# A change to a kernel

A Trainium2 kernel in raw Bass. Each change is traced through the code before it is run; then its result is given, and at the end why.

## The inputs

From the reference program:

~~~python
kernel_name = 'mk_decoder_postln_d4_seqx_r8_b21d94'
~~~

The reference program's inputs, by name, type and shape:

~~~text
x: float32 [8, 128, 512]
ctx_4096: float32 [8, 128, 512]
mask_BxSxS2_ff0: float32 [8, 128, 128]
L0_attn_wq: float32 [512, 512]
L0_attn_bq: float32 [512]
L0_attn_wk: float32 [512, 512]
L0_attn_bk: float32 [512]
L0_attn_wv: float32 [512, 512]
L0_attn_bv: float32 [512]
L0_attn_wl: float32 [512, 512]
L0_attn_bl: float32 [512]
L0_xattn_Wq: float32 [4096, 512]
L0_xattn_Wk: float32 [1024, 512]
L0_xattn_Wv: float32 [1024, 512]
L0_xattn_Wd: float32 [512, 4096]
L0_ffn_Wq: float32 [64, 512]
L0_ffn_Wr: float32 [48, 64]
L0_ffn_aux_keys: float32 [128, 64]
L0_ffn_aux_values: float32 [128, 512]
L0_ffn_Wvd: float32 [32, 512]
L0_ffn_Wvu: float32 [512, 32]
L0_ffn_Wu1: float32 [128, 512]
L0_ffn_bu1: float32 [128]
L0_ffn_Wu2: float32 [1, 128]
L0_ffn_bu2: float32 [1]
L0_ffn_gate_w1: float32 []
L0_ffn_gate_bias: float32 []
L0_ffn_log_rel: float32 [128]
L1_attn_Wq: float32 [512, 512]
L1_attn_Wk: float32 [512, 128]
L1_attn_Wv: float32 [512, 128]
L1_attn_Wo: float32 [512, 512]
L1_xattn_wq: float32 [512, 4096]
L1_xattn_wk: float32 [512, 1024]
L1_xattn_wv: float32 [512, 1024]
L1_xattn_wo: float32 [4096, 512]
L1_ffn_W_base: float32 [512, 512]
L1_ffn_b_base: float32 [512]
L1_ffn_W_gate: float32 [8, 512]
L1_ffn_W_thr: float32 [1, 512]
L1_ffn_b_thr: float32 [1]
L1_ffn_A: float32 [8, 16, 512]
L1_ffn_B: float32 [8, 512, 16]
L2_attn_Wq: float32 [512, 512]
L2_attn_bq: float32 [512]
L2_attn_Wk: float32 [512, 512]
L2_attn_bk: float32 [512]
L2_attn_Wv: float32 [512, 512]
L2_attn_bv: float32 [512]
L2_attn_Wo: float32 [512, 512]
L2_attn_bo: float32 [512]
L2_ffn_W_base: float32 [512, 512]
L2_ffn_b_base: float32 [512]
L2_ffn_W_router: float32 [8, 512]
L2_ffn_A: float32 [8, 16, 512]
L2_ffn_B: float32 [8, 512, 16]
L3_attn_Wqkv: float32 [512, 384]
L3_attn_bqkv: float32 [384]
L3_attn_Wo: float32 [128, 512]
L3_attn_bo: float32 [512]
L3_xattn_Wq: float32 [1536, 512]
L3_xattn_Wk: float32 [384, 512]
L3_xattn_Wv: float32 [384, 512]
L3_xattn_Wo: float32 [512, 1536]
L3_ffn_W_base: float32 [512, 512]
L3_ffn_b_base: float32 [512]
L3_ffn_W_router: float32 [8, 512]
L3_ffn_A: float32 [8, 16, 512]
L3_ffn_B: float32 [8, 512, 16]
~~~

## The kernel

This version passes the check below. Parts that the changes do not touch are left out, as marked.

~~~python
from contextlib import ExitStack
import numpy as np
import concourse.bass as bass
from concourse import mybir
F32 = mybir.dt.float32
ALU = mybir.AluOpType
ACT = mybir.ActivationFunctionType
AX = mybir.AxisListType
P = 128
B = 8
D = 512
KC = D // P
T = B * P
HALF = T // 2
NEG = -1e30
EPS = 1e-5
class Signal:
    def __init__(self, nc, stack, name, step=1):
        self.sem, self.step = stack.enter_context(nc.semaphore(name)), step
        self.count = self.base = 0
    def __call__(self, n):
        return self.sem, self.base + self.step * n
    def one(self):
        self.count += self.step
        return self.sem, self.step
    def all(self):
        return self.sem, self.count
    def close(self):
        self.base = self.count
def spread(t, n, at=1):
    if at == 1:
        return t.rearrange("p (o m) -> p o m", o=1).broadcast_to((t.shape[0], n, t.shape[1]))
    return t.rearrange("p (m o) -> p m o", o=1).broadcast_to((t.shape[0], t.shape[1], n))
def four(t):
    return t.rearrange("p (a n) -> p a n", a=4)
def rows_of(b):
    return slice(b * P, (b + 1) * P)
def build(nc, dram, out):
    with ExitStack() as stack:
        PE, AC, DV, PO, SP = nc.tensor, nc.scalar, nc.vector, nc.gpsimd, nc.sync
        engines = (PE, AC, DV, PO)
        signals = []
        def signal(name, step=1):
            signals.append(Signal(nc, stack, name, step))
            return signals[-1]
        def sbuf(name, shape, scope=stack):
            return scope.enter_context(nc.sbuf_tensor(name, shape, F32))
# ... lines 48 to 54 stand in the diff
        causal = const[:, P:2 * P]
        cos128, sin128 = const[:, 3 * P:4 * P], const[:, 4 * P:5 * P]
        cos16, sin16 = const[:, 5 * P:6 * P], const[:, 6 * P:7 * P]
        turn16 = const[:, 7 * P:8 * P]
        parity = const[:, 8 * P:8 * P + 2]
        ones = const[:, 8 * P + 2:8 * P + 4]
        eps_row, minus_half_row = const[:, 8 * P + 16:8 * P + 24], const[:, 8 * P + 24:8 * P + 32]
        xT_in, rows_in, ctx_in = signal("xT_in", 16), signal("rows_in", 16), signal("ctx_in", 16)
        weights_in = [signal(f"weights_in{n}", 16) for n in range(2)]
        stored = signal("stored", 16)
        dve_step, pool_step = signal("dve_step"), signal("pool_step")
        moments, rstd, normed, x_turned, xT_here = (signal(n) for n in ("moments", "rstd", "normed", "x_turned", "xT_here"))
        SP.dma_start(const[:, :], dram["const"]).then_inc(*xT_in.one())
        SP.dma_start(xT[:, :, :], dram["xT"]).then_inc(*xT_in.one())
        def then(instruction):
            instruction.then_inc(*dve_step.one())
            DV.wait_ge(*dve_step.all())
        class Arena:
            def __init__(self, stage):
                self.memory, self.here, self.at = arenas[stage % 2], weights_in[stage % 2], 0
            def place(self, rows, cols):
                view = self.memory[0:rows, self.at:self.at + cols]
                self.at += cols
                assert self.at <= self.memory.shape[1]
                return view
            def load(self, name, broadcast=False):
                a = dram[name]
                rows, cols = (P, a.shape[0]) if broadcast else (a.shape[0], int(np.prod(a.shape[1:])))
                view = self.place(rows, cols)
                if broadcast:
                    a = a.rearrange("(o n) -> o n", o=1).broadcast_to((P, cols))
                elif len(a.shape) == 3:
                    view = view.rearrange("p (k n) -> p k n", k=a.shape[1])
# ... lines 88 to 92 left out
        def norm():
# ... lines 94 to 104 left out
            def pool_norm():
                PO.wait_ge(*moments(1))
                PO.tensor_tensor(inverse[:, 0, :], mean_var[:, :, 1], eps_row, ALU.add).then_inc(*pool_step.one())
                PO.wait_ge(*pool_step.all())
                PO.tensor_tensor(inverse[:, 1, :], inverse[:, 0, :], minus_half_row, ALU.pow).then_inc(*rstd.one())
            def pe_norm():
                for b in range(B):
# ... lines 112 to 114 left out
                    for k in range(KC):
                        mm = PE.transpose(psum[b % 2][:, rows_of(k)], x[:, b, rows_of(k)], ident)
                    mm.then_inc(*x_turned.one())
            def act_norm():
                for b in range(B):
                    AC.wait_ge(*x_turned(b + 1))
                    AC.activation(xT[:, :, rows_of(b)], four(psum[b % 2][:, :]), ACT.Copy).then_inc(*xT_here.one())
# ... lines 122 to 129 left out
        CHUNKS = T // CH
        scratch = {n: nc.dram_tensor(f"scratch_{n}", (T * D,), F32, kind="Internal").ap() for n in "qkvo"}
# ... lines 132 to 141 left out
        def load_heads(stage):
            a = Arena(stage)
            v = {n: a.load(f"L0_attn_{n}") for n in ("wq", "wk", "wv", "bq", "bk")}
            v["bv"] = a.load("L0_attn_bv", broadcast=True)
            return v, a.here.all()
        def between_heads(stage, v, here):
            with ExitStack() as scope:
                QK = [sbuf(f"QK{n}_0", [P, T], scope) for n in range(2)]
                Vr = [sbuf(f"Vr{n}_0", [P, D], scope) for n in range(2)]
# ... lines 151 to 154 left out
                E = [sbuf(f"E{n}_s0", [P, 4, P], scope) for n in range(3)]
                small = [sbuf(f"sm{n}_s0", [P, 4], scope) for n in range(3)]
                PT = [sbuf(f"PT{n}_s0", [P, 4, P], scope) for n in range(2)]
                sums = sbuf("sums_s0", [P, 2, 16], scope)
                OT = sbuf("OT_s0", [P, 4, P], scope)
                rows = sbuf("O_rows", [P, B, D], scope)
# ... lines 161 to 165 left out
                units = CHUNKS * 4
                def cols(half):
                    return slice(half * HALF, (half + 1) * HALF)
                def sp_heads():
# ... lines 170 to 174 left out
                    for c in range(2):
                        SP.dma_start(q16[c][HD:HD + 4, :, :], dram["mask_rows"][0]).then_inc(*h_rows.one())
                        SP.dma_start(k16[c][HD:HD + 4, :, :], dram["mask_rows"][1]).then_inc(*h_rows.one())
# ... lines 178 to 198 left out
                    SP.dma_start(rows[:, :, :], scratch["o"].rearrange("(b p d) -> p b d", p=P, d=D)).then_inc(*h_back.one())
# ... lines 200 to 219 left out
                def dve_projections():
                    DV.wait_ge(*here)
                    n = 0
                    for which, bias in enumerate((v["bq"], v["bk"])):
                        for t in range(4):
                            for half in range(2):
# ... lines 226 to 228 left out
                                DV.tensor_scalar(QK[t % 2][:, cols(half)], psum[n % 2][:, :], bias[:, t:t + 1], 1.0 if which else 0.25, ALU.add, ALU.mult).then_inc(*h_biased.one())
# ... lines 230 to 236 left out
                def pool_heads():
# ... lines 238 to 240 left out
                    PO.wait_ge(*h_clear(1))
# ... lines 242 to 246 left out
                def pe_attention():
                    def turn(h):
# ... lines 249 to 251 left out
                        for q in range(4):
                            mm = PE.transpose(psum[7][:, rows_of(q)], OT[:, q, :], ident)
                        mm.then_inc(*h_oturn.one())
                    PE.wait_ge(*h_rows(4))
                    for step in range(units + 5):
                        if step >= 8 and step % 4 == 0:
                            turn((step - 8) // 4)
                        if 2 <= step < units + 2:
# ... lines 260 to 263 left out
                            for j in range(4):
                                mm = PE.transpose(psum[2 + u % 2][:, rows_of(j)], E[u % 3][:, j, :], ident)
                            mm.then_inc(*h_pturn.one())
                        if step < units:
# ... lines 268 to 279 left out
                        if 3 <= step < units + 3:
# ... lines 281 to 287 left out
                            for j in range(4):
                                mm = PE.matmul(psum[4 + h % 2][32 * j:32 * j + 32, rows_of(u % 4)], V32[h % 2][:, 4 * (u % 4) + j, :], PT[u % 2][:, j, :], start=True, stop=True)
                            mm.then_inc(*h_mix.one())
                def act_attention():
                    def ot(h):
# ... lines 293 to 295 left out
                        AC.activation(OT[:, :, :], four(psum[4 + h % 2][:, :]), ACT.Copy).then_inc(*h_ot.one())
# ... lines 297 to 300 left out
                    for step in range(units + 6):
# ... lines 302 to 305 left out
                        if 2 <= step < units + 2 and step % 2 == 0:
# ... lines 307 to 310 left out
                            AC.activation(PT[0][:, :, :], four(psum[2][:, :]), ACT.Copy).then_inc(*h_pt_act.one())
                        if step < units:
# ... lines 313 to 316 left out
                            for j in range(4):
                                ins = AC.activation(E[u % 3][:, j, :], score_bank(u)[:, rows_of(j)], ACT.Exp, bias=small[u % 3][:, j:j + 1], scale=1.0)
                            ins.then_inc(*h_exp.one())
                def dve_attention():
                    def divide(h):
                        bank = psum[7][:, :].rearrange("p (h e) -> p h e", e=32)
# ... lines 323 to 325 left out
                        then(DV.reciprocal(sums[:, h % 2, :], bank[:, :, HD]))
                        DV.tensor_tensor(O[h % 2][:, :, :], bank[:, :, 0:HD], spread(sums[:, h % 2, :], HD, at=2), ALU.mult).then_inc(*h_divided.one())
                    for step in range(units + 5):
                        if step >= 8 and step % 4 == 0:
                            divide((step - 8) // 4)
                        if step < units:
# ... lines 332 to 335 left out
                            DV.tensor_reduce(small[u % 3][:, :], four(score_bank(u)[:, :]), AX.X, ALU.max, negate=True).then_inc(*h_top.one())
                        if 2 <= step < units + 2 and step % 2 == 1:
# ... lines 338 to 340 left out
                                DV.wait_ge(*h_mix(u - 1))
                            DV.tensor_copy(PT[1][:, :, :], four(psum[3][:, :])).then_inc(*h_pt_dve.one())
                def dve_sum():
                    DV.wait_ge(*h_back(1))
                    DV.wait_ge(*rows_in.all())
                    for b in range(B):
                        DV.tensor_tensor(x[:, b, :], x[:, b, :], rows[:, b, :], ALU.add).then_inc(*h_sum.one())
                    DV.wait_ge(*h_sum(B))
                sp_heads()
                pe_projections()
                pe_attention()
                act_attention()
                dve_projections()
                dve_attention()
                dve_sum()
# ... lines 356 to 367 stand in the diff
                SP.wait_ge(*free)
# ... lines 369 to 531 stand in the diff
                dve_cross()
                pool_cross()
            norm()
        SLOTS, BOT, RD, VB = 128, 64, 48, 32
        g_prep, g_prep_mm, g_ones = signal("slots_table_copied"), signal("slots_table_product"), signal("slots_ones_set")
        g_var, g_log = signal("slots_variance"), signal("slots_log_here")
        g_scores, g_hidden, g_turn, g_mix = (signal(f"slots_{n}") for n in ("scored", "hidden", "turned", "mixed"))
        g_exp_in, g_exp, g_et, g_double = signal("slots_exp_input"), signal("slots_exped"), signal("slots_et_here"), signal("slots_doubled")
        g_sum = signal("slots_x_added")
        def load_slots(stage, free):
            SP.wait_ge(*free)
            a = Arena(stage)
            v = {n: a.load(f"L0_ffn_{n}") for n in ("Wq", "WrT", "Wr", "aux_keysT", "aux_valuesT", "WvdT", "WvuT", "Wu1T")}
            v.update({n: a.load(f"L0_ffn_{n}", broadcast=True) for n in ("bu1", "Wu2", "bu2", "gate_w1", "gate_bias", "log_rel")})
            return v, a.here.all()
        def slots(stage, v, here):
            with ExitStack() as scope:
                G = sbuf("G", [P, KC, 2 * SLOTS], scope)
                values = sbuf("slot_values", [SLOTS, D], scope)
# ... lines 551 to 559 left out
                sc, at, rep, sel, E, h, p, g = (sbuf(f"slot_{n}", [P, SLOTS], scope) for n in ("sc", "at", "rep", "sel", "E", "h", "p", "g"))
                ET = sbuf("slot_ET", [SLOTS, P], scope)
                x2 = sbuf("slot_x2", [P, D], scope)
                def pe_slots():
# ... lines 564 to 581 left out
                    for b in range(B):
                        if b:
                            PE.wait_ge(*g_sum(b))
                        for k in range(KC):
                            mm = PE.matmul(psum[0][:, 0:2 * SLOTS], xT[:, k, rows_of(b)], G[:, k, :], start=k == 0, stop=k == KC - 1)
                        mm.then_inc(*g_scores.one())
                        for k in range(KC):
                            mm = PE.matmul(psum[1][:, 0:P], xT[:, k, rows_of(b)], v["Wu1T"][:, k, :], start=k == 0, stop=k == KC - 1)
                        mm.then_inc(*g_hidden.one())
                        PE.wait_ge(*g_exp(4 * b + 1))
                        PE.transpose(psum[2][:, 0:P], E[:, :], ident).then_inc(*g_turn.one())
                        PE.wait_ge(*g_et(b + 1))
                        PE.matmul(psum[3][:, :], ET[:, :], values[:, :], start=True, stop=True).then_inc(*g_mix.one())
                def act_slots():
                    AC.wait_ge(*xT_here.all())
                    AC.wait_ge(*g_var(1))
                    AC.activation(lv[:, :], mv[:, :, 1], ACT.Ln, bias=ones[:, 0:1]).then_inc(*g_log.one())
                    for b in range(B):
# ... lines 600 to 602 left out
                        AC.activation(E[:, :], at[:, :], ACT.Exp, bias=c[:, 16:17], accum_out=c[:, 17:18]).then_inc(*g_exp.one())
# ... lines 604 to 606 left out
                        AC.activation(ET[:, :], psum[2][:, 0:P], ACT.Copy).then_inc(*g_et.one())
                        AC.wait_ge(*g_exp_in(4 * b + 2))
                        AC.activation(g[:, :], p[:, :], ACT.Exp, scale=-2.0 * float(np.sqrt(2.0 / np.pi))).then_inc(*g_exp.one())
                        AC.wait_ge(*g_exp_in(4 * b + 3))
                        AC.activation(c[:, 20:21], c[:, 19:20], ACT.Exp, scale=-1.0).then_inc(*g_exp.one())
                        AC.wait_ge(*g_exp_in(4 * b + 4))
                        AC.activation(c[:, 23:24], c[:, 22:23], ACT.Exp, scale=-1.0).then_inc(*g_exp.one())
                def pool_slots():
                    PO.wait_ge(*xT_here.all())
                    PO.memset(ones_sq[:, :], 1.0).then_inc(*g_ones.one())
                    for b in range(B):
                        if b:
                            PO.wait_ge(*g_sum(b))
                        PO.tensor_tensor(x2[:, :], x[:, b, :], x[:, b, :], ALU.add).then_inc(*g_double.one())
                def dve_slots():
# ... lines 622 to 628 left out
                    DV.tensor_copy(G[:, :, 0:SLOTS], four(psum[1][:, :]))
                    DV.tensor_copy(G[:, :, SLOTS:], four(psum[2][:, :])).then_inc(*g_prep.one())
# ... lines 631 to 641 left out
                    DV.tensor_reduce(c[:, 0:1], lv[:, :], AX.X, ALU.add).then_inc(*g_prep.one())
# ... lines 643 to 649 left out
                    for b in range(B):
# ... lines 651 to 658 left out
                        DV.tensor_reduce(c[:, 16:17], at[:, :], AX.X, ALU.max, negate=True).then_inc(*g_exp_in.one())
# ... lines 660 to 701 left out
        def load_experts(stage, free):
            SP.wait_ge(*free)
            a = Arena(stage)
            layer = {5: "L1", 8: "L2", 11: "L3"}[stage]
# ... lines 706 to 714 left out
        def experts(stage, parts, here):
            with ExitStack() as scope:
# ... lines 717 to 724 left out
                def pe_experts():
                    PE.wait_ge(*xT_here.all())
                    PE.wait_ge(*here)
                    for i in range(B // 2):
# ... lines 729 to 741 left out
                        for c in range(2):
# ... lines 743 to 746 left out
                            PE.transpose(psum[4 + c][:, 0:P], hw[c][:, :, :].rearrange("p e r -> p (e r)"), ident).then_inc(*e_turned.one())
# ... lines 748 to 751 left out
                def act_experts():
                    AC.wait_ge(*xT_here.all())
                    for i in range(B // 2):
# ... lines 755 to 759 left out
                        for c in range(2):
# ... lines 761 to 764 left out
                            AC.activation(hwT[c][:, :], psum[4 + c][:, 0:P], ACT.Copy).then_inc(*e_copied.one())
                def pool_experts():
                    PO.wait_ge(*xT_here.all())
                    PO.wait_ge(*here)
                    for b in range(B):
                        PO.tensor_tensor(x[:, b, :], x[:, b, :], parts["bias"], ALU.add).then_inc(*e_biased.one())
                def dve_experts():
# ... lines 772 to 775 left out
                    for i in range(B // 2):
# ... lines 777 to 812 left out
                        for c in range(2):
# ... lines 814 to 816 left out
                            DV.tensor_tensor(hw[c][:, :, :], psum[c][:, 0:P].rearrange("p (e r) -> p e r", e=E_),
                                             spread(wt[:, c, :], R_, at=2), ALU.mult).then_inc(*e_weighted.one())
# ... lines 819 to 836 left out
        def feature_attention(stage, ctx, here):
            scale = float(P) ** -0.5
            units = B * KC
            with ExitStack() as scope:
                E = [sbuf(f"E_feature{n}", [P, D], scope) for n in range(3)]
                PT = [sbuf(f"PT_feature{c}", [P, KC, D], scope) for c in range(2)]
                small = sbuf("small_feature", [P, 4, units], scope)
# ... lines 844 to 869 left out
                def act_feature():
                    AC.wait_ge(*xT_here.all())
                    for step in range(units + 2):
                        if step >= 2:
# ... lines 874 to 878 left out
                            AC.activation(PT[b % 2][:, :, rows_of(j)], four(psum[4 + u % 2][:, :]), ACT.Copy).then_inc(*f_pt.one())
                        if step < units:
# ... lines 881 to 884 left out
                            AC.activation(E[u % 3][:, :], psum[u % 3][:, :], ACT.Exp, bias=small[:, 1, u:u + 1], scale=scale, accum_out=small[:, 2, u:u + 1]).then_inc(*f_exp.one())
                def dve_feature():
                    DV.wait_ge(*xT_here.all())
                    for step in range(units + 2):
# ... lines 889 to 892 left out
                        if step < units:
# ... lines 894 to 896 left out
                            DV.tensor_scalar(small[:, 1, u:u + 1], small[:, 0, u:u + 1], scale, None, ALU.mult).then_inc(*f_top.one())
                            DV.wait_ge(*f_exp(u + 1))
                            then(DV.reciprocal(small[:, 3, u:u + 1], small[:, 2, u:u + 1]))
                            DV.tensor_scalar(E[u % 3][:, :], E[u % 3][:, :], small[:, 3, u:u + 1], None, ALU.mult).then_inc(*f_prob.one())
# ... lines 901 to 915 left out
        def single_head(stage, v, here):
            scale = float(P) ** -0.5
            with ExitStack() as scope:
                QK = sbuf("QK9", [P, 2, T], scope)
                V = sbuf("V9", [P, B, P], scope)
                E = [sbuf(f"E{n}_9", [P, 4, P], scope) for n in range(2)]
                small = [sbuf(f"sm{n}_9", [P, 4, 4], scope) for n in range(2)]
                PT = [sbuf(f"PT{n}_9", [P, 4, P], scope) for n in range(2)]
                OT = [sbuf(f"OT{n}_9", [P, 4, P], scope) for n in range(2)]
                def pe_single():
# ... lines 926 to 944 left out
                    for u in range(2):
                        bank = psum[6 + u]
# ... lines 947 to 956 left out
                        for j in range(4):
# ... lines 958 to 960 left out
                            PE.matmul(psum[b % 2][:, :], OT[u][:, j, :], v["Wo"], start=True, stop=True).then_inc(*o_out.one())
                def act_single():
# ... lines 963 to 968 left out
                    for u in range(2):
                        AC.wait_ge(*o_turned(u + 1))
                        AC.activation(PT[u][:, :, :], four(psum[6 + u][:, :]), ACT.Copy).then_inc(*o_pt.one())
                        AC.wait_ge(*o_mix(u + 1))
                        AC.activation(OT[u][:, :, :], four(psum[6 + u][:, :]), ACT.Copy).then_inc(*o_ot.one())
                def pool_single():
                    PO.wait_ge(*xT_here.all())
                    PO.wait_ge(*here)
                    for b in range(B):
                        PO.tensor_tensor(x[:, b, :], x[:, b, :], v["bo"], ALU.add).then_inc(*o_biased.one())
                def dve_single():
                    DV.wait_ge(*xT_here.all())
                    DV.wait_ge(*here)
                    for n in range(4):
                        which, half = n // 2, n % 2
                        DV.wait_ge(*o_proj(n + 1))
                        DV.tensor_scalar(QK[:, which, half * HALF:(half + 1) * HALF], psum[n % 2][:, :], v["bqk"][:, which:which + 1], None, ALU.add).then_inc(*o_keyed.one())
                    for half in range(2):
                        DV.wait_ge(*o_vmm(half + 1))
                        DV.tensor_tensor(V[:, 4 * half:4 * half + 4, :], four(psum[2 + half][:, :]), spread(v["bv"], 4), ALU.add).then_inc(*o_v.one())
# ... lines 989 to 1011 left out
        def load_latent(stage, free):
            SP.wait_ge(*free)
            a = Arena(stage)
            views = {}
# ... lines 1016 to 1019 left out
        def latent(stage, views, here):
            wq, wk, wv, wo = (views[n] for n in ("wq", "wk", "wv", "wo"))
            scale = float(H96) ** -0.5
            with ExitStack() as scope:
                QT = sbuf("QT10", [H96, 4, T], scope)
                KT = sbuf("KT10", [H96, B, 2, P], scope)
                V = sbuf("V10", [P, 2, B, H96], scope)
                E = [sbuf(f"E{n}_10", [P, 4, 2 * P], scope) for n in range(3)]
                small = [sbuf(f"sm{n}_10", [P, 4, 4], scope) for n in range(3)]
                PT = sbuf("PT10", [P, 2, 4, P], scope)
                OT = [sbuf(f"OT{n}_10", [H96, 4, P], scope) for n in range(2)]
                jobs = [(KT[:, 4 * half:4 * half + 4, s, :], source, half, wk[:, :, :]) for s, source in ((0, ctxT), (1, xT)) for half in range(2)]
                jobs += [(four(QT[:, h, half * HALF:(half + 1) * HALF]), xT, half, wq[:, :, h * H96:(h + 1) * H96]) for h in range(4) for half in range(2)]
                vjobs = [(s, source, half) for s, source in ((0, ctxT), (1, xT)) for half in range(2)]
                nj = len(jobs) + len(vjobs)
# ... lines 1035 to 1102 left out
                def projected(engine, n, g):
                    if n < len(jobs):
                        dst, source = jobs[n][0], four(psum[6 + n % 2][0:H96, :])
                    else:
                        s, _, half = vjobs[n - len(jobs)]
                        dst, source = V[:, s, 4 * half:4 * half + 4, :], four(psum[6 + n % 2][:, 0:4 * H96])
                    engine.wait_ge(*l_mm(nj * g + n + 1))
                    return dst, source
                def act_latent():
                    AC.wait_ge(*xT_here.all())
                    for g in range(G4):
                        if g:
                            AC.wait_ge(*l_mix(B * g))
                        for n in range(1, nj, 2):
                            dst, source = projected(AC, n, g)
                            AC.activation(dst, source, ACT.Copy).then_inc(*l_odd.one())
                        for step in range(B + 2):
# ... lines 1120 to 1125 left out
                            if step < B:
                                u = B * g + step
                                e, sm = E[u % 3], small[u % 3]
# ... lines 1129 to 1131 left out
                                for j in range(4):
                                    source = psum[2 * (u % 2) + j // 2][:, j % 2 * 256:(j % 2 + 1) * 256]
                                    ins = AC.activation(e[:, j, :], source, ACT.Exp, bias=sm[:, 1, j:j + 1], scale=scale, accum_out=sm[:, 2, j:j + 1])
                                ins.then_inc(*l_exp.one())
                def dve_latent():
                    DV.wait_ge(*xT_here.all())
                    for g in range(G4):
                        if g:
                            DV.wait_ge(*l_mix(B * g))
                        for n in range(0, nj, 2):
                            dst, source = projected(DV, n, g)
                            DV.tensor_copy(dst, source).then_inc(*l_even.one())
                        for step in range(B + 3):
# ... lines 1145 to 1150 left out
                            if step < B:
                                u = B * g + step
                                e, sm = E[u % 3], small[u % 3]
# ... lines 1154 to 1172 left out
                qkv_base, wo_base = l_wqkv_in.count - 48, l_wo_in.count - 16
# ... lines 1174 to 1197 left out
        def small_attention(stage, v, here):
# ... lines 1199 to 1201 left out
            with ExitStack() as scope:
                QT = sbuf(f"QT{stage}", [P, 4, T], scope)
                KT = sbuf(f"KT{stage}", [P, kt, T], scope)
                KTb = [sbuf(f"KTb{c}_{stage}", [P, kt, 2, P], scope) for c in range(2)]
                V = [sbuf(f"V{c}_{stage}", [P, kv, 32], scope) for c in range(2)]
                O = [sbuf(f"O{c}_{stage}", [P, HEADS, HD], scope) for c in range(2)]
                raw = [sbuf(f"raw{n}_{stage}", [P, D], scope) for n in range(2)]
                turned = [sbuf(f"turned{n}_{stage}", [P, D], scope) for n in range(2)]
                S = [sbuf(f"S{n}_s{stage}", [P, 4, P], scope) for n in range(3)]
                E = [sbuf(f"E{n}_s{stage}", [P, 4, P], scope) for n in range(3)]
                small = [sbuf(f"sm{n}_s{stage}", [P, 4], scope) for n in range(3)]
                PT = [sbuf(f"PT{n}_s{stage}", [P, 4, P], scope) for n in range(2)]
                sums = sbuf(f"sums_s{stage}", [P, 2, 16], scope)
                OT = sbuf(f"OT_s{stage}", [P, 4, P], scope)
                jobs = [(dst, weight, bias, t, half) for dst, weight, bias, tiles in ((QT, v["Wq"], v.get("bq"), 4), (KT, v["Wk"], v.get("bk"), kt))
                        for t in range(tiles) for half in range(2)]
                nj = len(jobs)
# ... lines 1219 to 1378 left out
                def dve_attention():
# ... lines 1380 to 1385 left out
                    def value_copy(b):
                        nv = kv * HD
                        product = psum[7][:, 0:nv].rearrange("p (h d) -> p h d", d=HD)
                        DV.wait_ge(*s_vmm(b + 1))
                        if b >= 2:
                            DV.wait_ge(*s_mix(8 * b - 8))
                        if rotary:
                            ins = DV.tensor_copy(V[b % 2][:, :, 0:HD], product)
                        else:
                            ins = DV.tensor_tensor(V[b % 2][:, :, 0:HD], product, v["bv"].rearrange("p (h d) -> p h d", d=HD), ALU.add)
                        ins.then_inc(*s_v.one())
                    def divide(h):
                        b, part = divmod(h, 2)
                        bank = psum[7][:, :].rearrange("p (h e) -> p h e", e=32)
# ... lines 1400 to 1453 left out
        plan = ((load_heads, between_heads), (load_cross, cross), (load_slots, slots), (load_rotary16, small_attention),
# ... lines 1455 to 1460 left out
        for stage, (_, run) in enumerate(plan):
# ... lines 1462 to 1472 left out
def rope(dim, positions):
    f = np.float32
    inv = (f(1.0) / f(10000.0) ** (np.arange(0, dim, 2, dtype=f) / f(dim))).astype(f)
    ang = np.arange(positions, dtype=f)[None, :] * inv[:, None]
    return np.cos(ang).astype(f), np.sin(ang).astype(f)
# ... lines 1478 to 1502 left out
    for layer, stage in (("L1", 5), ("L2", 8), ("L3", 11)):
# ... lines 1504 to 1514 left out
    for layer, names, flip in (("L0", ("Wq", "Wk", "Wv", "Wd"), True), ("L1", ("wq", "wk", "wv", "wo"), False)):
# ... lines 1516 to 1529 left out
    for layer, heads, w in (("L1", [4 * j + t for j, t in places], i["L1_attn_Wo"]),
                            ("L2", [8 * t + j for j, t in places], i["L2_attn_Wo"].T)):
# ... lines 1532 to 1556 left out
def kernel(**inputs):
# ... lines 1558 to 1561 left out
    dram = {k: nc.dram_tensor(f"in_{k}", v.shape, mybir.dt.from_np(v.dtype), kind="ExternalInput").ap() for k, v in arrays.items()}
# ... lines 1563 to 1566 left out
~~~

## The check

Each version is built for the chip and then run in the instruction-level simulator with its race detector on. The run must end, and the outputs must be finite and agree with the reference within bounds. A version can fail by a data race, a semaphore race, a deadlock, NaN or inf, wrong values, a read of memory that it has not written, or a refusal by the build. The simulator fills memory that was never written with NaN and refuses most reads of bytes that still belong to an earlier tile. The race detector takes semaphore waits and drains, with what follows from them, as order. Queue order serves between TensorE's matmuls and transposes, except in the row-tile case below; on another engine it does not order a compute instruction's write after an earlier compute instruction's read, whatever the distance. It also counts as data races, when nothing orders them, two engines on one PSUM bank and 32-partition quadrant, reads included; two matmuls from different row tiles of one tiling mode into one bank and quadrant; and two Pool instructions in which different Q7 cores both read or both write the same 16 partitions, the cores being counted from each operand's start partition. A wait on an engine's compute instruction covers its earlier compute instructions. Most reads of SBUF or PSUM bytes last written under another tensor's name are refused, padding included.

## Change 1, to the kernel above

~~~diff
--- before.py
+++ after.py
@@ -48,7 +48,7 @@
         x = sbuf("x", [P, B, D])
         xT = sbuf("xT", [P, KC, T])
         ctxT = sbuf("ctxT", [P, KC, T])
-        arenas = [sbuf(f"weights{n}", [P, (9240, 5632)[n]]) for n in range(2)]
+        arenas = [sbuf(f"weights{n}", [P, 9240]) for n in range(2)]
         psum = [stack.enter_context(nc.psum_tensor(f"bank{n}", [P, 512], F32)) for n in range(8)]
         const = sbuf("const", [P, dram["const"].shape[1]])
         ident = const[:, 0:P]
@@ -356,12 +356,15 @@
                 pool_heads()
             norm()
         G8 = 8
-        xwqkv_in, xwo_in = signal("cross_wqkv_in", 16), signal("cross_wo_in", 16)
+        xwqkv_in, xwo_in = [signal(f"cross_wqkv_in{n}", 16) for n in range(2)], signal("cross_wo_in", 16)
         x_proj, x_cos, x_roped = signal("cross_projected"), signal("cross_cos_taken"), signal("cross_roped")
         xv_mm, xv_here = signal("cross_v_product"), signal("cross_v_here")
         x_score, x_masked, x_top, x_exp = (signal(f"cross_{n}") for n in ("scored", "masked", "top", "exped"))
         x_prob, x_pturn, x_pt = (signal(f"cross_{n}") for n in ("probs", "probs_turned", "pt_here"))
         x_mix, x_ot, x_out, x_sum = (signal(f"cross_{n}") for n in ("mixed", "ot_here", "out_product", "x_added"))
+        def load_cross_qkv(layer, views, g):
+            for name in ("wq", "wk", "wv"):
+                SP.dma_start(views[name][g % 2], dram[f"{layer}_x{name}"][g]).then_inc(*xwqkv_in[g % 2].one())
         def load_cross(stage, free):
             layer = {1: "L0", 4: "L1"}[stage]
             if free:
@@ -369,163 +372,215 @@
             a = Arena(stage)
             if stage == 1:
                 SP.dma_start(ctxT[:, :, :], dram["ctxT"]).then_inc(*ctx_in.one())
-            views = {}
-            for name, shape in (("wq", (KC, D)), ("wk", (KC, P)), ("wv", (KC, P)), ("wo", (4, D))):
-                views[name] = a.place(P, shape[0] * shape[1]).rearrange("p (k n) -> p k n", k=shape[0])
-                SP.dma_start(views[name], dram[f"{layer}_x{name}"][0]).then_inc(*(xwo_in if name == "wo" else xwqkv_in).one())
+            views = {name: [a.place(P, KC * n).rearrange("p (k n) -> p k n", k=KC) for _ in range(2)] for name, n in (("wq", D), ("wk", P), ("wv", P))}
+            views["wo"] = a.place(P, 4 * D).rearrange("p (k n) -> p k n", k=4)
+            for g in range(2):
+                load_cross_qkv(layer, views, g)
+            SP.dma_start(views["wo"], dram[f"{layer}_xwo"][0]).then_inc(*xwo_in.one())
             if stage == 4:
                 views["mask"] = a.load("mask")
             return layer, views, a.here.all()
         def cross(stage, layer, views, here):
-            wq, wk, wv, wo = (views[n] for n in ("wq", "wk", "wv", "wo"))
+            wo = views["wo"]
+            units = B * G8
+            qkv_base, wo_base = [s.count - 48 for s in xwqkv_in], xwo_in.count - 16
             with ExitStack() as scope:
-                QT = sbuf(f"QT{stage}", [P, 4, T], scope)
-                KT = sbuf(f"KT{stage}", [P, T], scope)
-                V = sbuf(f"V{stage}", [P, B, P], scope)
+                QT = [sbuf(f"QT{n}_{stage}", [P, 4, T], scope) for n in range(2)]
+                KT = [sbuf(f"KT{n}_{stage}", [P, T], scope) for n in range(2)]
+                V = [sbuf(f"V{n}_{stage}", [P, B, P], scope) for n in range(2)]
                 turned = [sbuf(f"turned{n}_{stage}", [P, 4, P], scope) for n in range(2)]
                 S = [sbuf(f"S{n}_x{stage}", [P, 4, P], scope) for n in range(3)]
                 E = [sbuf(f"E{n}_x{stage}", [P, 4, P], scope) for n in range(3)]
                 small = [sbuf(f"sm{n}_x{stage}", [P, 3, 4], scope) for n in range(3)]
                 PT = [sbuf(f"PT{n}_{stage}", [P, 4, P], scope) for n in range(2)]
                 OT = [sbuf(f"OT{n}_{stage}", [P, 4, P], scope) for n in range(2)]
-                jobs = [(KT[:, h * HALF:(h + 1) * HALF], ctxT[:, :, h * HALF:(h + 1) * HALF], wk) for h in range(2)]
-                jobs += [(QT[:, j, h * HALF:(h + 1) * HALF], xT[:, :, h * HALF:(h + 1) * HALF], wq[:, :, rows_of(j)])
-                         for j in range(4) for h in range(2)]
-                nj = len(jobs)
+                NJ, NR = 12, 10
+                plan = (2, 2, 2, 2, 2, 1, 1, 0)
+                def jobs_at(step, part):
+                    g, b = divmod(step, B)
+                    if g + 1 >= G8:
+                        return []
+                    first = sum(plan[:b])
+                    mine = [(g + 1, i) for i in range(first, first + plan[b])]
+                    return mine[:1] if part == 0 else mine[1:]
+                def is_value(i):
+                    return i in (4, 5)
+                def roped_index(g, i):
+                    return NR * g + (i if i < 4 else i - 2)
+                def head_of(i):
+                    return 0 if i < 4 else (i - 4) // 2
+                def half_of(i):
+                    return slice(HALF, T) if i % 2 else slice(0, HALF)
+                def roped_to(g, i):
+                    return KT[g % 2][:, half_of(i)] if i < 2 else QT[g % 2][:, head_of(i), half_of(i)]
                 def sp_cross():
-                    for g in range(1, G8):
-                        SP.wait_ge(*xv_mm(2 * g))
-                        for name in ("wq", "wk", "wv"):
-                            SP.dma_start(views[name], dram[f"{layer}_x{name}"][g]).then_inc(*xwqkv_in.one())
-                        SP.wait_ge(*x_out(B * g))
-                        SP.dma_start(wo, dram[f"{layer}_xwo"][g]).then_inc(*xwo_in.one())
+                    for g in range(G8):
+                        if g + 2 < G8:
+                            SP.wait_ge(*x_proj(NR * (g + 1)))
+                            load_cross_qkv(layer, views, g + 2)
+                        if g:
+                            SP.wait_ge(*x_out(B * g))
+                            SP.dma_start(wo, dram[f"{layer}_xwo"][g]).then_inc(*xwo_in.one())
                 def pe_cross():
+                    def job(g, i):
+                        bank = psum[i % 2]
+                        if i == 0:
+                            PE.wait_ge(xwqkv_in[g % 2].sem, qkv_base[g % 2] + 48 * (g // 2 + 1))
+                        before = (g, i - 2) if i >= 2 else (g - 1, i + NJ - 2)
+                        if before[0] >= 0:
+                            if is_value(before[1]):
+                                PE.wait_ge(*xv_here(2 * before[0] + before[1] - 3))
+                            else:
+                                PE.wait_ge(*x_cos(roped_index(*before) + 1))
+                        if is_value(i):
+                            half = i - 4
+                            for b in range(4 * half, 4 * half + 4):
+                                for k in range(KC):
+                                    mm = PE.matmul(bank[:, rows_of(b % 4)], ctxT[:, k, rows_of(b)], views["wv"][g % 2][:, k, :], start=k == 0, stop=k == KC - 1)
+                            mm.then_inc(*xv_mm.one())
+                        else:
+                            source = ctxT if i < 2 else xT
+                            for k in range(KC):
+                                weight = views["wk"][g % 2][:, k, :] if i < 2 else views["wq"][g % 2][:, k, rows_of(head_of(i))]
+                                mm = PE.matmul(bank[:, :], weight, source[:, k, half_of(i)], start=k == 0, stop=k == KC - 1)
+                            mm.then_inc(*x_proj.one())
                     PE.wait_ge(*xT_here.all())
                     PE.wait_ge(*ctx_in.all())
-                    for g in range(G8):
-                        PE.wait_ge(xwqkv_in.sem, qkv_base + 48 * (g + 1))
-                        for n, (dst, source, weight) in enumerate(jobs):
-                            if n >= 2:
-                                PE.wait_ge(*x_cos(nj * g + n - 1))
-                            elif g:
-                                PE.wait_ge(*xv_here(2 * g - 1 + n))
-                            for k in range(KC):
-                                mm = PE.matmul(psum[n % 2][:, :], weight[:, k, :], source[:, k, :], start=k == 0, stop=k == KC - 1)
-                            mm.then_inc(*x_proj.one())
-                        for half in range(2):
-                            PE.wait_ge(*x_cos(nj * g + nj - 1 + half))
-                            for b in range(4 * half, 4 * half + 4):
-                                for k in range(KC):
-                                    mm = PE.matmul(psum[half][:, rows_of(b % 4)], ctxT[:, k, rows_of(b)], wv[:, k, :], start=k == 0, stop=k == KC - 1)
-                            mm.then_inc(*xv_mm.one())
-                        PE.wait_ge(*x_roped(nj * (g + 1)))
-                        PE.wait_ge(*xv_here(2 * (g + 1)))
-                        for step in range(B + 3):
-                            if 2 <= step < B + 2:
-                                u = B * g + step - 2
-                                bank = psum[4 + u % 2]
-                                PE.wait_ge(*x_prob(u + 1))
-                                if u >= 2:
-                                    PE.wait_ge(*x_pt(u - 1))
-                                for h in range(4):
-                                    mm = PE.transpose(bank[:, rows_of(h)], E[u % 3][:, h, :], ident)
-                                mm.then_inc(*x_pturn.one())
-                            if step < B:
-                                u = B * g + step
-                                bank = psum[2 + u % 2]
-                                if u >= 2:
-                                    PE.wait_ge(*x_masked(u - 1))
-                                for h in range(4):
-                                    mm = PE.matmul(bank[:, rows_of(h)], QT[:, h, rows_of(step)], KT[:, rows_of(step)], start=True, stop=True)
-                                mm.then_inc(*x_score.one())
-                            if step >= 3:
-                                u = B * g + step - 3
-                                if step == 3:
-                                    PE.wait_ge(xwo_in.sem, wo_base + 16 * (g + 1))
-                                PE.wait_ge(*x_ot(u + 1))
-                                if u:
-                                    PE.wait_ge(*x_sum(u))
-                                for h in range(4):
-                                    mm = PE.matmul(psum[7][:, :], OT[u % 2][:, h, :], wo[:, h, :], start=h == 0, stop=h == 3)
-                                mm.then_inc(*x_out.one())
-                            if 2 <= step < B + 2:
-                                u = B * g + step - 2
-                                PE.wait_ge(*x_pt(u + 1))
-                                if u:
-                                    PE.wait_ge(*x_ot(u))
-                                PE.matmul(psum[6][:, :], V[:, step - 2, :], PT[u % 2][:, :, :], start=True, stop=True).then_inc(*x_mix.one())
+                    for i in range(NJ):
+                        job(0, i)
+                    for step in range(units + 3):
+                        if step < units:
+                            u = step
+                            g, b = divmod(u, B)
+                            if b == 0:
+                                PE.wait_ge(*x_roped(NR * (g + 1)))
+                            if u >= 2:
+                                PE.wait_ge(*x_masked(u - 1))
+                            for h in range(4):
+                                mm = PE.matmul(psum[2 + u % 2][:, rows_of(h)], QT[g % 2][:, h, rows_of(b)], KT[g % 2][:, rows_of(b)], start=True, stop=True)
+                            mm.then_inc(*x_score.one())
+                        for j in jobs_at(step, 0):
+                            job(*j)
+                        if 2 <= step < units + 2:
+                            u = step - 2
+                            PE.wait_ge(*x_prob(u + 1))
+                            if u >= 2:
+                                PE.wait_ge(*x_pt(u - 1))
+                            for h in range(4):
+                                mm = PE.transpose(psum[4 + u % 2][:, rows_of(h)], E[u % 3][:, h, :], ident)
+                            mm.then_inc(*x_pturn.one())
+                        if step >= 3:
+                            u = step - 3
+                            if u % B == 0:
+                                PE.wait_ge(xwo_in.sem, wo_base + 16 * (u // B + 1))
+                            PE.wait_ge(*x_ot(u + 1))
+                            if u:
+                                PE.wait_ge(*x_sum(u))
+                            for h in range(4):
+                                mm = PE.matmul(psum[7][:, :], OT[u % 2][:, h, :], wo[:, h, :], start=h == 0, stop=h == 3)
+                            mm.then_inc(*x_out.one())
+                        if 2 <= step < units + 2:
+                            u = step - 2
+                            g, b = divmod(u, B)
+                            PE.wait_ge(*x_pt(u + 1))
+                            if b == 0:
+                                PE.wait_ge(*xv_here(2 * (g + 1)))
+                            if u:
+                                PE.wait_ge(*x_ot(u))
+                            PE.matmul(psum[6][:, :], V[g % 2][:, b, :], PT[u % 2][:, :, :], start=True, stop=True).then_inc(*x_mix.one())
+                        for j in jobs_at(step, 1):
+                            job(*j)
                 def act_cross():
+                    def value_copy(g, i):
+                        half = i - 4
+                        if g >= 2:
+                            AC.wait_ge(*x_mix(B * (g - 1)))
+                        AC.wait_ge(*xv_mm(2 * g + half + 1))
+                        AC.activation(V[g % 2][:, 4 * half:4 * half + 4, :], four(psum[i % 2][:, :]), ACT.Copy).then_inc(*xv_here.one())
                     AC.wait_ge(*xT_here.all())
-                    for g in range(G8):
-                        if g:
-                            AC.wait_ge(*x_mix(B * g))
-                        for half in range(2):
-                            AC.wait_ge(*xv_mm(2 * g + half + 1))
-                            AC.activation(V[:, 4 * half:4 * half + 4, :], four(psum[half][:, :]), ACT.Copy).then_inc(*xv_here.one())
-                        for step in range(B + 2):
-                            if step >= 2:
-                                u = B * g + step - 2
-                                AC.wait_ge(*x_pturn(u + 1))
-                                if u >= 2:
-                                    AC.wait_ge(*x_mix(u - 1))
-                                AC.activation(PT[u % 2][:, :, :], four(psum[4 + u % 2][:, :]), ACT.Copy).then_inc(*x_pt.one())
-                            if step < B:
-                                u = B * g + step
-                                s, e, sm = S[u % 3], E[u % 3], small[u % 3]
-                                AC.wait_ge(*x_top(u + 1))
-                                if u >= 3:
-                                    AC.wait_ge(*x_pturn(u - 2))
-                                for j in range(4):
-                                    ins = AC.activation(e[:, j, :], s[:, j, :], ACT.Exp, bias=sm[:, 0, j:j + 1], scale=1.0, accum_out=sm[:, 1, j:j + 1])
-                                ins.then_inc(*x_exp.one())
+                    for i in range(NJ):
+                        if is_value(i):
+                            value_copy(0, i)
+                    for step in range(units + 2):
+                        if step < units:
+                            u = step
+                            s, e, sm = S[u % 3], E[u % 3], small[u % 3]
+                            AC.wait_ge(*x_top(u + 1))
+                            if u >= 3:
+                                AC.wait_ge(*x_pturn(u - 2))
+                            for j in range(4):
+                                ins = AC.activation(e[:, j, :], s[:, j, :], ACT.Exp, bias=sm[:, 0, j:j + 1], scale=1.0, accum_out=sm[:, 1, j:j + 1])
+                            ins.then_inc(*x_exp.one())
+                        for j in jobs_at(step, 0):
+                            if is_value(j[1]):
+                                value_copy(*j)
+                        if step >= 2:
+                            u = step - 2
+                            AC.wait_ge(*x_pturn(u + 1))
+                            if u >= 2:
+                                AC.wait_ge(*x_mix(u - 1))
+                            AC.activation(PT[u % 2][:, :, :], four(psum[4 + u % 2][:, :]), ACT.Copy).then_inc(*x_pt.one())
+                            AC.wait_ge(*x_mix(u + 1))
+                            if u >= 2:
+                                AC.wait_ge(*x_out(u - 1))
+                            AC.activation(OT[u % 2][:, :, :], four(psum[6][:, :]), ACT.Copy).then_inc(*x_ot.one())
+                        for j in jobs_at(step, 1):
+                            if is_value(j[1]):
+                                value_copy(*j)
                 def dve_cross():
+                    lo, hi = slice(0, P // 2), slice(P // 2, P)
+                    def rope(g, i):
+                        j, bank, dst = roped_index(g, i), psum[i % 2], roped_to(g, i)
+                        t = turned[j % 2]
+                        if i == 0 and g >= 2:
+                            DV.wait_ge(*x_score(B * (g - 1)))
+                        DV.wait_ge(*x_proj(j + 1))
+                        if j >= 2:
+                            DV.wait_ge(*x_roped(j - 1))
+                        DV.tensor_tensor(t[hi, :, :], four(bank[lo, :]), spread(sin128[lo, :], 4), ALU.mult)
+                        DV.tensor_tensor(t[lo, :, :], four(bank[hi, :]), spread(sin128[hi, :], 4), ALU.mult)
+                        DV.tensor_tensor(four(dst), four(bank[:, :]), spread(cos128, 4), ALU.mult).then_inc(*x_cos.one())
                     DV.wait_ge(*xT_here.all())
                     if stage == 4:
                         DV.wait_ge(*here)
-                    lo, hi = slice(0, P // 2), slice(P // 2, P)
-                    for g in range(G8):
-                        if g:
-                            DV.wait_ge(*x_score(B * g))
-                        for n, (dst, source, weight) in enumerate(jobs):
-                            j, bank, t = nj * g + n, psum[n % 2], turned[n % 2]
-                            DV.wait_ge(*x_proj(j + 1))
-                            if j >= 2:
-                                DV.wait_ge(*x_roped(j - 1))
-                            DV.tensor_tensor(t[hi, :, :], four(bank[lo, :]), spread(sin128[lo, :], 4), ALU.mult)
-                            DV.tensor_tensor(t[lo, :, :], four(bank[hi, :]), spread(sin128[hi, :], 4), ALU.mult)
-                            DV.tensor_tensor(four(dst), four(bank[:, :]), spread(cos128, 4), ALU.mult).then_inc(*x_cos.one())
-                        for step in range(B + 3):
-                            if step < B:
-                                u = B * g + step
-                                s, e, sm = S[u % 3], E[u % 3], small[u % 3]
-                                DV.wait_ge(*x_score(u + 1))
-                                if u >= 3:
-                                    DV.wait_ge(*x_exp(u - 2))
-                                mask = spread(causal, 4) if stage == 1 else spread(views["mask"][:, step, :], 4)
-                                DV.scalar_tensor_tensor(s[:, :, :], four(psum[2 + u % 2][:, :]), P ** -0.5, mask, ALU.mult, ALU.add).then_inc(*x_masked.one())
-                                DV.wait_ge(*x_masked(u + 1))
-                                DV.tensor_reduce(sm[:, 0, :], s[:, :, :], AX.X, ALU.max, negate=True).then_inc(*x_top.one())
-                                DV.wait_ge(*x_exp(u + 1))
-                                then(DV.reciprocal(sm[:, 2, :], sm[:, 1, :]))
-                                DV.tensor_tensor(e[:, :, :], e[:, :, :], spread(sm[:, 2, :], P, at=2), ALU.mult).then_inc(*x_prob.one())
-                            if step >= 3:
-                                u, b = B * g + step - 3, step - 3
-                                DV.wait_ge(*x_out(u + 1))
-                                DV.tensor_tensor(x[:, b, :], psum[7][:, :], x[:, b, :], ALU.add).then_inc(*x_sum.one())
-                            if 2 <= step < B + 2:
-                                u = B * g + step - 2
-                                DV.wait_ge(*x_mix(u + 1))
-                                if u >= 2:
-                                    DV.wait_ge(*x_out(u - 1))
-                                DV.tensor_copy(OT[u % 2][:, :, :], four(psum[6][:, :])).then_inc(*x_ot.one())
-                    DV.wait_ge(*x_sum(B * G8))
+                    for i in range(NJ):
+                        if not is_value(i):
+                            rope(0, i)
+                    for step in range(units + 3):
+                        if step < units:
+                            u = step
+                            s, e, sm = S[u % 3], E[u % 3], small[u % 3]
+                            DV.wait_ge(*x_score(u + 1))
+                            if u >= 3:
+                                DV.wait_ge(*x_exp(u - 2))
+                            mask = spread(causal, 4) if stage == 1 else spread(views["mask"][:, u % B, :], 4)
+                            DV.scalar_tensor_tensor(s[:, :, :], four(psum[2 + u % 2][:, :]), P ** -0.5, mask, ALU.mult, ALU.add).then_inc(*x_masked.one())
+                            DV.wait_ge(*x_masked(u + 1))
+                            DV.tensor_reduce(sm[:, 0, :], s[:, :, :], AX.X, ALU.max, negate=True).then_inc(*x_top.one())
+                        for j in jobs_at(step, 0):
+                            if not is_value(j[1]):
+                                rope(*j)
+                        if step < units:
+                            DV.wait_ge(*x_exp(u + 1))
+                            then(DV.reciprocal(sm[:, 2, :], sm[:, 1, :]))
+                            DV.tensor_tensor(e[:, :, :], e[:, :, :], spread(sm[:, 2, :], P, at=2), ALU.mult).then_inc(*x_prob.one())
+                        if step >= 3:
+                            u = step - 3
+                            b = u % B
+                            DV.wait_ge(*x_out(u + 1))
+                            DV.tensor_tensor(x[:, b, :], psum[7][:, :], x[:, b, :], ALU.add).then_inc(*x_sum.one())
+                        for j in jobs_at(step, 1):
+                            if not is_value(j[1]):
+                                rope(*j)
+                    DV.wait_ge(*x_sum(units))
                 def pool_cross():
                     PO.wait_ge(*xT_here.all())
-                    for j in range(nj * G8):
-                        dst = four(jobs[j % nj][0])
-                        PO.wait_ge(*x_cos(j + 1))
-                        PO.tensor_tensor(dst, dst, turned[j % 2][:, :, :], ALU.add).then_inc(*x_roped.one())
-                qkv_base, wo_base = xwqkv_in.count - 48, xwo_in.count - 16
+                    for g in range(G8):
+                        for i in range(NJ):
+                            if not is_value(i):
+                                j, dst = roped_index(g, i), four(roped_to(g, i))
+                                PO.wait_ge(*x_cos(j + 1))
+                                PO.tensor_tensor(dst, dst, turned[j % 2][:, :, :], ALU.add).then_inc(*x_roped.one())
                 sp_cross()
                 pe_cross()
                 act_cross()
~~~

### Trace

1. Hunks in order.
 - `arenas`: both weight buffers become 9240 columns (arena 1 grows by 3608 fp32, 14432 B per partition).
 - `xwqkv_in` becomes two semaphores, one per weight slot; `load_cross_qkv` loads group g into slot g % 2.
 - `load_cross`: wq, wk, wv get two slots each, `wo` one.
 - `cross`: QT, KT and V are doubled. One flat pipeline runs over 64 units, with projection jobs of group g+1 threaded into steps of group g. Banks are 0/1 for jobs, 2/3 scores, 4/5 transposes, 6 mix, 7 output.
 - `sp_cross`: new prefetch order. `OT` evacuation moves from the Vector queue to the Scalar queue; value copies stay on Scalar. Pool follows the new index map.

2. Arena capacity. wq 2·4·512 = 4096, wk 1024, wv 1024, wo 2048: 8192 columns. Stage 4 adds `mask`, indexed `[:, u % B, :]`, 8·128 = 1024: 9216, within 9240. Stage 1 uses arena 1 with 8192, hence the widening.

3. SBUF in the cross scope. QT 32768, KT 8192, V 8192, turned 4096, S 6144, E 6144, small 144, PT 4096, OT 4096: 73872 B. Arenas 73920, x, xT and ctxT 49152, const at least 4224: 127296. The sum is 201168 B plus small unseen buffers; the Trainium skill's SBUF page gives about 208 KiB (212992 B) usable, so about 11.8 KB remains. Other scopes also carry the extra 14432 B. With kt = 4 and kv = 32, small_attention comes to roughly 80 KB, still inside. The `between_heads` total cannot be formed, since lines 151-154 are left out; that remains an unseen risk.

4. Do the job numbers agree on all engines? `plan` sums to 12. At b = 0..6 the jobs are (0,1), (2,3), (4,5), (6,7), (8,9), 10, 11; group 7 returns [] because `g + 1 >= G8`, and so do steps 64 to 66. `roped_index` maps 0,1,2,3,6..11 to 0..9, the order in which PE increments `x_proj`. `head_of` gives 0,1,2,3 for pairs (2,3), (6,7), (8,9), (10,11). Parity of j equals parity of i, and `turned[j % 2]` agrees between DV and Pool, which both take j from `roped_index`.

5. Banks 0/1. Job i waits for the reader of job i−2. For i = 6, before is 4 and the wait is `xv_here(2g+1)`; for i = 7 it is `xv_here(2g+2)`; for i = 0 in g = 1 it is `x_cos(9)`, roped index 8. Each wait covers the sole reader, and `x_cos` sits on the last of the three DV reads. No two engines meet in a bank.

6. Weight slots. `PE.wait_ge(xwqkv_in[g % 2].sem, qkv_base[g % 2] + 48 * (g // 2 + 1))`: g = 0 needs 48 on slot 0, g = 1 needs 48 on slot 1, g = 2 needs 96 on slot 0. Could increments of g+2 meet the wait of g? SP issues g+2 only after `x_proj(NR * (g + 1))`, from job (g, 11), which follows that wait and all value matmuls of g on PE. The DMA page's warning about two in-flight DMAs sharing a semaphore is met: within a group, the wait asks for the full 48. After stage 1 each slot has received four loads; stage 4 adds 48 to each, and `count - 48` gives its base. This assumes stage 4's load is traced after stage 1's run, which the left-out lines decide; the removed code computed the base inside the same function too.

7. SP order: is there a cycle? g = 0: x_proj(10), load 2. g = 1: x_proj(20) (PE step 6), load 3, x_out(8) (step 10), wo 1, needed at step 11. g = 2: x_proj(30) (step 14), load 4, x_out(16) (step 18), wo 2, needed at step 19. Load 3 is queued before x_out(8) and is needed at step 16. g = 6 and 7 only move wo. No wait of SP needs a later SP entry.

8. The four-engine loop at step s. PE: score s, job, transpose s−2, output s−3, mix s−2, job. The transpose needs prob s−2 from DV step s−2. The output needs OT s−3 from Scalar step s−1, whose mix is in PE step s−1, and x_sum s−4 from DV step s−1. Mix s−2 needs PT s−2, which Scalar does after exp s; exp s needs top s, needing the already issued score s and DV finished with s−1. DV step s−1 needs only exp s−1, output s−4 and jobs PE issued in s−1. No cycle appears.

9. Do the inserted jobs block this? Job 7 at step 3, part 1, waits for the copy of job 5 at Scalar step 2, part 1; that follows OT 0, whose mix precedes job 5 on PE. Job 6 at step 3 part 0 waits for the copy of job 4, in Scalar step 2 before PT. DV's part-0 rope sits before the exp wait, but needs only a job that PE issued after score s. The prologue interleaves jobs 4 and 5 similarly: Scalar copies, then jobs 6 and 7 proceed.

10. Reuse of QT, KT and V. `rope` at i = 0, g ≥ 2 waits `x_score(B * (g - 1))`: for g = 2, eight scores, all of group 0, the previous user of slot 0. Later jobs of the group follow on DV. `value_copy` waits `x_mix(B * (g - 1))`: for g = 2, mix 7 is done in PE step 9, and the copy is at step 10. Consumers wait `x_roped(NR * (g + 1))` and `xv_here(2 * (g + 1))` at b == 0.

11. Scalar's new OT write: `AC.wait_ge(*x_out(u - 1))` covers the read of u−2, and `x_mix(u + 1)` the bank. PE's next mix waits `x_ot(u)`. The Scalar read of PSUM into SBUF is legal. The removed DV copy took its x_mix and x_out waits with it; these are reproduced here.

12. Same-engine hazards on DV. Writing sm[:, 2] for u after reading it for u−3: `x_exp(u + 1)` follows Scalar's wait `x_pturn(u - 2)`, which follows PE's wait for `x_prob(u - 2)`; ordered. The S write is covered by `x_exp(u - 2)`, and top u−3 precedes that exp. Adding into x[:, b] reads a sum written eight units earlier; `x_out(u + 1)` follows PE's `x_sum(u)`, which covers it. `turned[j % 2]` is covered by `x_roped(j - 1)`. Pool's in-place additions touch distinct slots between waits.

13. Names and first reads. Both slots of QT, KT, V, turned, PT and OT are wholly written under their own names before use. `plan` and `rope` are local to the nested functions and hide nothing needed there. Totals per stage stay 80 for x_proj, x_cos and x_roped, and 16 for xv_mm and xv_here.

14. Weighing: no fault found. The riskiest new access is the overwrite of KT/QT slot g % 2 a group ahead, closed by `DV.wait_ge(*x_score(B * (g - 1)))`; next is the weight prefetch, closed by `SP.wait_ge(*x_proj(NR * (g + 1)))`. The remaining doubt is SBUF space in unseen scopes, which would be a build refusal. The forecast is that it passes.

Verdict before the run: it passes the check (chance of passing: 86 in 100).

### Result

The version passed the check. It also gave the right result on a Trainium2 chip.

## Why change 1 passed

A near version deadlocked:

~~~text
DeadlockException: Deadlock detected!
simulate(): machine quiescent with 17 timeline(s) still parked — deadlock:
  core 0 I-2641: parked on SemWait { wait: SyncWait { sync_type: semaphore, id: 157, ant_name: Some("cross_out_product"), wait_mode: sem_ge_imm, wait_value: Some(8), wait_reg: None }, receive_overhead_ns: 0 }
  core 0 I-3028: parked on SemWait { wait: SyncWait { sync_type: semaphore, id: 154, ant_name: Some("cross_pt_here"), wait_mode: sem_ge_imm, wait_value: Some(8), wait_reg: None }, receive_overhead_ns: 12 }
[cut]
~~~

From that version to this one (the hunks that bear on the fault; 2 others are left out):

~~~diff
--- before.py
+++ after.py
@@ -405,11 +405,13 @@
                     return mine[:1] if part == 0 else mine[1:]
                 def is_value(i):
-                    return i in (2, 3)
+                    return i in (4, 5)
                 def roped_index(g, i):
-                    return NR * g + (i if i < 2 else i - 2)
+                    return NR * g + (i if i < 4 else i - 2)
+                def head_of(i):
+                    return 0 if i < 4 else (i - 4) // 2
                 def half_of(i):
                     return slice(HALF, T) if i % 2 else slice(0, HALF)
                 def roped_to(g, i):
-                    return KT[g % 2][:, half_of(i)] if i < 2 else QT[g % 2][:, (i - 4) // 2, half_of(i)]
+                    return KT[g % 2][:, half_of(i)] if i < 2 else QT[g % 2][:, head_of(i), half_of(i)]
                 def sp_cross():
                     for g in range(G8):
@@ -491,5 +493,5 @@
                 def act_cross():
                     def value_copy(g, i):
-                        half = i - 2
+                        half = i - 4
                         if g >= 2:
                             AC.wait_ge(*x_mix(B * (g - 1)))
~~~

The likeliest place to break is the value copy on the Scalar queue. From group 2 on it waits `AC.wait_ge(*x_mix(B * (g - 1)))` before overwriting a V slot, and for a part-0 job it sits before the PT copy of the same step. The line that keeps this live is `return i in (4, 5)`. With `plan = (2, 2, 2, 2, 2, 1, 1, 0)`, jobs 4 and 5 fall in the third step of a group. The first affected step is 10, while PE issues the mix of unit 7 in step 9, so `x_mix(8)` needs nothing Scalar has yet to do.

The near version had `return i in (2, 3)`, so job (2, 2) fell in step 9, part 0. Scalar then waited for eight mixes before copying PT for unit 7. PE's mix of unit 7 waited `x_pt(u + 1)`, which is 8, for that very copy. The message's `cross_pt_here` at 8 is likely this PE wait. `cross_out_product` at 8 is likely SP's `x_out(B * g)` for g = 1, a consequence. The message names no engine, and the Scalar wait is not in the part shown.

The rule comes from the code: each queue stops at an unmet wait, and here each waited on an instruction behind the other's.

The trace in hindsight. The forecast was right. Step 10 decided it: "mix 7 is done in PE step 9, and the copy is at step 10" is exactly the order that the near version lost, though the step used it for reuse of V and not for liveness. Step 9 is false in "needs only a job that PE issued after score s": `rope` also waits `x_roped(j - 1)`, and at i = 0 with g ≥ 2 `x_score(B * (g - 1))`. Step 8 left out the `x_mix` wait that can stand before PT, and its "DV step s−1 needs only exp s−1, output s−4 and jobs PE issued in s−1" is false in the same way as step 9, since a rope in that step also waits for Pool's `x_roped(j - 1)`. The space doubt of steps 3 and 14 and the tracing-order assumption of step 6 rested on left-out lines; the pass settles both for this build.

To carry over. When jobs for the next group are threaded into a software pipeline, place each job's slot-reuse wait in its queue and check that the awaited instruction does not need something later on that same queue, at the first group that reuses a slot.
